# A change to a kernel

A Trainium2 kernel in raw Bass. Each change is traced through the code before it is run; then its result is given, and at the end why.

## The inputs

From the reference program:

~~~python
kernel_name = 'mk_macaron_d1_jaxref_r8_033e99'
~~~

The reference program's inputs, by name, type and shape:

~~~text
L0_attn_x: float32 [4, 1024, 128]
L0_attn_norm1_w: float32 [128]
L0_attn_in_proj_w: float32 [548, 128]
L0_attn_conv_w: float32 [288, 4]
L0_attn_conv_b: float32 [288]
L0_attn_A_log: float32 [4, 16]
L0_attn_dt_bias: float32 [4]
L0_attn_D: float32 [4]
L0_attn_out_proj_w: float32 [128, 256]
L0_attn_norm2_w: float32 [128]
L0_attn_gate_w: float32 [352, 128]
L0_attn_up_w: float32 [352, 128]
L0_attn_down_w: float32 [128, 352]
L0_ffn_sw1: float32 [128, 256]
L0_ffn_sw2: float32 [128, 256]
L0_ffn_sw3: float32 [256, 128]
L0_ffn_ew1: float32 [8, 128, 256]
L0_ffn_ew2: float32 [8, 128, 256]
L0_ffn_ew3: float32 [8, 256, 128]
L0_ffn_rw: float32 [128, 8]
L0_ffn_rb: float32 [8]
~~~

## The kernel

This version passes the check below. Parts that the changes do not touch are left out, as marked.

~~~python
import numpy as np
import concourse.bass as bass
from concourse import mybir
from contextlib import ExitStack
F32 = mybir.dt.float32
F32R = mybir.dt.float32r
U32 = mybir.dt.uint32
I16 = mybir.dt.int16
BF16 = mybir.dt.bfloat16
ALU = mybir.AluOpType
ACT = mybir.ActivationFunctionType
P = 128
TOK = 4096
BT = 512
NB = TOK // BT
TT = BT // P
HID = 256
NE = 8
WIDE = 2 * P
NT = 2 * TOK // WIDE + NE - 1
STRIDE = TOK + WIDE
DUMMY = NE * STRIDE
ROW = P + 2
# ... lines 24 to 33 stand in the diff
SEQ = TOK // NSEQ
SQ = SEQ // BT
DI = 256
NH = 4
DH = DI // NH
DS = 16
TAPS = 4
CH = 32
CT = P // CH
CB = BT // CH
FF = 352
FC = 3
RMS_EPS = 1e-6
IN_COLS = 2 * DI + 2 * DS + NH
ROUND = 1.5 * 2 ** 23
TWO_PI = 6.283185
LARGEST = 5e34
C_NORM1, C_NORM2, C_CONVB, C_CONVBC, C_ALOG, C_DTB, C_D, C_OFFC, C_OFFB, C_TAPBC = 0, 1, 2, 4, 5, 6, 7, 9, 10, 11
NCOL = 15
ARENA = 9219
class Steps:
    def __init__(self, eng, sem, per, turn):
        self.eng, self.sem, self.per, self.turn, self.k = eng, sem, per, turn, 0
    def step(self, instruction):
        self.k += 1
        instruction.then_inc(self.sem, 1)
    def settle(self):
        self.eng.wait_ge(self.sem, self.turn * self.per + self.k)
    def close(self):
        assert self.k == self.per, (self.k, self.per)
class Own:
    def __init__(self, eng, sem):
        self.eng, self.sem, self.k = eng, sem, 0
    def step(self, instruction):
        self.k += 1
        instruction.then_inc(self.sem, 1)
    def settle(self):
        self.eng.wait_ge(self.sem, self.k)
def macaron(nc, A, out):
    ctx = ExitStack()
    with ctx:
# ... lines 75 to 177 left out
        w_down = sb("w_down", [P, FC, P])
# ... lines 179 to 231 left out
        hf = part(1, [P, FC, BT])
# ... lines 233 to 270 left out
        logits_read = sem("logits_read")
# ... lines 272 to 277 left out
        rank_read = sem("rank_read")
# ... lines 279 to 310 left out
        (amv_ready, arstd_ready, zn_ready, zt_ps_ready, zt_ready, bc_ps_ready, dt_ps_ready, silu_bc_done,
         bct_ps_ready, bc_n2_ready, bc_norm_ready, bcn_ready, rep_ps_ready, softplus_parts, dt_ready, theta_ready,
         inv_ready, decay_args_ready, decays_ready, angle_in_ready, turns_ready, phase_c_ready, phase_b_ready,
         sine_c_done, sine_b_done, cf_ready, cfs_ready, bf_ready, cfx_ready, tm_ps_ready, tm_ready, gram_ps_ready,
         gram_ready, ds_ps_ready, state_ready, o_ps_ready, y_ready, mix_ps_ready, hmv_ready, hr_ready, hn_ready,
         hnt_ps_ready, hnt_ready, gate_ps_ready, up_ps_ready, silu_g_done, hf_ready, ffn_ps_ready, mixer_done,
# ... lines 317 to 324 left out
        u_ps_ready, z_ps_ready, silu_u_done, silu_z_done = ([sem(f"m_{n}{k}") for k in range(2)] for n in ("u_ps", "z_ps", "silu_u", "silu_z"))
        (bc_raw_ready, bc_conv_ready, bc_rep_ready, logs_ready, h_added, rep_c_read, rep_b_read, mix_read) = (
            sem("m_" + n) for n in ("bc_raw", "bc_conv", "bc_rep", "logs", "h_added", "rep_c_read", "rep_b_read", "mix_read"))
        def xt_slot(turn):
            return xt_at[turn % 4 if turn < NB + AHEAD else turn % 2]
# ... lines 330 to 332 left out
        def after(eng, semaphore, value):
            if not (isinstance(value, int) and value <= 0):
                eng.wait_ge(semaphore, value)
        def do(work, block, *which):
            if block:
                work(*block, *which)
        def early(block):
            return block if block and SQ * block[0] + block[1] < EARLY else None
# ... lines 341 to 355 left out
        def _(sp):
# ... lines 357 to 388 left out
            for call in range(2):
# ... lines 390 to 397 left out
                sp.wait_ge(b_ps_ready, 2 * (NB, NB + AHEAD)[call])
# ... lines 399 to 446 left out
        def pool_mixer(pool, ffn_own):
# ... lines 448 to 516 left out
                pool.wait_ge(decays_ready, 3 * n + 3)
                pool.tensor_tensor(cfs[:, q, :].rearrange("p (t j c) -> p t j c", t=TT, j=CT),
                                   t6[q].rearrange("p (t j c) -> p t j c", t=TT, j=CT),
                                   to_chunk.broadcast_to([P, TT, CT, CH]), ALU.mult).then_inc(cfs_ready, 1)
            def gated_output(b, q, i):
                n = SQ * b + q
                at = slice(2 * i * P, 2 * (i + 1) * P)
                pool.wait_ge(oy_ready, 2 * n + i + 1)
                pool.wait_ge(silu_z_done[0], n + 1)
                pool.wait_ge(silu_z_done[1], n + 1)
                pool.tensor_tensor(zs[:, q, :, at], zs[:, q, :, at], us[:, q, :, at], ALU.mult).then_inc(y_ready, 1)
            def tail(b, q):
                pool.wait_ge(hmv_ready, SQ * b + q + 1)
                pool.tensor_tensor(hsm[:, 2, :], hsm[:, 1, :], minus_half[:, 0, :], ALU.pow).then_inc(hr_ready, 1)
            def h_norm(b, q):
                n = SQ * b + q
                pool.wait_ge(hr_ready, n + 1)
                after(pool, hnt_ps_ready, n)
                for t in range(TT):
                    r = pool.tensor_scalar(hn[:, t, :], hb[:, t, :], hsm[:, 2, t:t + 1], None, ALU.mult)
                r.then_inc(hn_ready, 1)
            def h_add(b, q):
                n = SQ * b + q
                pool.wait_ge(hmv_ready, n + 1)
                at = slice(n * TT, (n + 1) * TT)
                pool.tensor_tensor(x[:, at, :], x[:, at, :], hb, ALU.add).then_inc(h_added, 1)
            def dt_sum(b, q):
                n = SQ * b + q
                pool.wait_ge(softplus_parts, n + 1)
                pool.tensor_tensor(t1[q], t0[q], t1[q], ALU.add).then_inc(dt_ready, 1)
            def angle_in(b, q):
                pool.wait_ge(inv_ready, SQ * b + q + 1)
                pool.tensor_tensor(t2[q], t2[q], t4[q], ALU.mult).then_inc(angle_in_ready, 1)
            def route_rstd(b, q):
                n = SQ * b + q
                if n == 0:
                    pool_rows_again(pool)
                pool_rstd(pool, ffn_own, NB + n)
            def route_scatter(b, q, k):
                pool_scatter(pool, NB + SQ * b + q, (2 * k, 2 * k + 1))
            def body(at):
# ... lines 558 to 566 stand in the diff
                do(c_relative, at(-4))
# ... lines 568 to 577 stand in the diff
            pool.iota(iota[:, :], pattern=[[0, TT], [1, NE]], base=0, channel_multiplier=0,
                      allow_small_or_imprecise_dtypes=True).then_inc(route_const, 1)
            pool.iota(rows[:, :, P + 1].rearrange("p (n t) -> p n t", t=TT), pattern=[[2 * BT, NB], [2, TT]], base=0, channel_multiplier=2 * TT,
                      allow_small_or_imprecise_dtypes=True).then_inc(route_const, 1)
            pool.iota(region[:, :], pattern=[[STRIDE, NE]], base=0, channel_multiplier=0,
                      allow_small_or_imprecise_dtypes=True).then_inc(route_const, 1)
            pool.iota(base[:, 0, :], pattern=[[STRIDE, NE]], base=0, channel_multiplier=0,
                      allow_small_or_imprecise_dtypes=True).then_inc(route_const, 1)
            pool.iota(tile_iota[:, :], pattern=[[1, NT]], base=0, channel_multiplier=0,
                      allow_small_or_imprecise_dtypes=True).then_inc(route_const, 1)
            pool.iota(tile_row[:, :], pattern=[[WIDE, NT]], base=0, channel_multiplier=0,
                      allow_small_or_imprecise_dtypes=True).then_inc(route_const, 1)
            pool.memset(fill[:, :, 0:P], 0.0).then_inc(route_const, 1)
            pool.memset(fill[:, :, P:P + 1], -1.0).then_inc(route_const, 1)
            pool.memset(fill[:, :, P + 1:P + 2], float(4 * TOK)).then_inc(route_const, 1)
            pool.memset(ones[:, :], 1.0).then_inc(rank_const, 1)
            pool.memset(earlier[:, :], 1.0).then_inc(rank_const, 1)
            pool.wait_ge(rank_const, 2)
            pool.affine_select(out=earlier[:, :], in_=earlier[:, :], compare_op=ALU.is_gt, fill=0.0, base=0,
                               pattern=[[1, P]], channel_multiplier=-1).then_inc(rank_const, 1)
        def pool_rstd(pool, own, turn, blocks=1):
            at = slice(turn % NB, turn % NB + blocks)
            pool.wait_ge(mv_ready, turn + blocks)
            own.step(pool.tensor_scalar(var_eps[:, at, :], mv[:, at, :, 1], LN_EPS, None, ALU.add))
            own.settle()
            pool.tensor_tensor(rstd[:, at, :], var_eps[:, at, :], minus_half[:, 0:blocks, :], ALU.pow).then_inc(rstd_ready, blocks)
        def pool_scatter(pool, turn, which=range(2 * TT)):
            n = turn % NB
            pool.wait_ge(pos_ready, turn + 1)
            for i in which:
                if NB <= turn < NB + PACED and i % 2 == 0:
                    pool.wait_ge(scattered, 16 * (turn * 2 * TT + i))
                pool.indirect_dma_start(xs, bass.IndirectOffsetOnAxis(pos[:, n, i:i + 1], 0),
                                        rows[:, n * TT + i % TT, :], None).then_inc(scattered, 16)
        def pool_rows_again(pool):
            pool.wait_ge(combined, NB)
            pool.iota(rows[:, :, P + 1].rearrange("p (n t) -> p n t", t=TT), pattern=[[2 * BT, NB], [2, TT]], base=0, channel_multiplier=2 * TT,
                      allow_small_or_imprecise_dtypes=True).then_inc(tokens_again, 1)
        def pool_answers(pool, call, p):
            pair = call * NT + p
            pool.wait_ge(dest_ready, pair + 1)
# ... lines 619 to 624 left out
        def pool_ffn(pool, own, call):
# ... lines 626 to 637 left out
            else:
                for n in range(EARLY, NB):
# ... lines 640 to 659 left out
        def act_mixer(act):
# ... lines 661 to 702 left out
            def silu_z(b, q, k):
# ... lines 704 to 706 left out
                act.activation(zs[:, q, k, :], pb["z"][k], ACT.Silu).then_inc(silu_z_done[k], 1)
# ... lines 708 to 771 left out
            def tm_copy(b, q, k):
# ... lines 773 to 776 left out
                act.activation(tm[:, k % 2, :], pb["tm"][k][:, 0:DI + P], ACT.Copy).then_inc(tm_ready, 1)
            def hnt_copy(b, q):
                n = SQ * b + q
                act.wait_ge(hnt_ps_ready, n + 1)
                after(act, up_ps_ready, FC * n)
                act.activation(hnt, pb["hnt"], ACT.Copy, scale=col[:, C_NORM2:C_NORM2 + 1]).then_inc(hnt_ready, 1)
            def silu_gate(b, q, c):
                n = SQ * b + q
                rows = slice(0, min(P, FF - c * P))
                act.wait_ge(gate_ps_ready, FC * n + c + 1)
# ... lines 787 to 805 left out
            def body(at):
# ... lines 807 to 830 left out
                do(route_copy, early(at(-9)))
# ... lines 832 to 847 left out
        def act_xt(act, turn):
            act.wait_ge(xt_ps_ready, turn + 1)
            if turn >= NB + AHEAD:
# ... lines 851 to 878 left out
            if p >= 2:
                act.wait_ge(hid_e_done, turn - 1)
            act.activation(silu_a[:, p % 2, :], ps_pair[p % 2][:, 0, :], ACT.Silu).then_inc(silu_e_done, 1)
        def act_finish(act, n):
            act.wait_ge(block_in[n], 16 * 3)
            for t in range(TT):
                second = y_in[1][:, n, t, P:2 * P]
                r = act.activation(second, second, ACT.Copy, scale=share[:, 1, n * TT + t:n * TT + t + 1])
            r.then_inc(second_scaled, 1)
        def act_ffn(act):
            act_xt(act, 0)
            act_xt(act, 1)
            act.wait_ge(shared_in, 48)
            act.activation(w_shared_down[:, :, :], w_shared_down[:, :, :], ACT.Copy, scale=0.5).then_inc(shared_down_ready, 1)
            for n in range(NB + 1):
                if n:
                    act_silu(act, n - 1, 0)
                if n + 2 < NB:
                    act_xt(act, n + 2)
                if n:
                    act_silu(act, n - 1, 1)
                if n < NB:
                    act_w_hi(act, n)
            act_mixer_const(act)
            act_experts(act, 0)
        def act_ffn_again(act):
            act_xt(act, NB)
            act_xt(act, NB + 1)
            for n in range(AHEAD):
                act_silu(act, NB + n, 0)
                if EARLY + n < NB:
                    act_route_xt(act, EARLY + n, ps_t)
                act_silu(act, NB + n, 1)
                if n + 2 < AHEAD:
                    act_xt(act, NB + n + 2)
            act_experts(act, 1)
        def act_late(act):
            act_xt(act, NB + AHEAD)
            act_xt(act, NB + AHEAD + 1)
            for n in range(AHEAD, NB):
                act_silu(act, NB + n, 0)
# ... lines 920 to 928 stand in the diff
            which = which_table(mybir.EngineType.Activation, 0)
            act_choose(act, call, 0, which)
            act_choose(act, call, 1, which)
            act_tanh(act, call)
            act_split(act, call, 0)
            act_split(act, call, 1)
            for p in range(-1, NT):
                if p + 1 < NT:
                    act_silu_e(act, call, p + 1)
                if p + 3 < NT:
                    act_split(act, call, p + 3)
                if 2 <= p + 3 < NT:
                    if (p + 3) % GROUP == 0:
                        which += which_table(mybir.EngineType.Activation, p + 3)
                    act_choose(act, call, p + 3, which)
        @block.scalar
        def _(act):
            act_ffn(act)
            act.wait_ge(mixer_const, MIXER_CONST)
            act_mixer(act)
            act_ffn_again(act)
            act_late(act)
        def dve_mixer_const(dve):
            dve.wait_ge(conv_in, 32)
            for k in range(TAPS):
                r = dve.tensor_tensor(w_tap[:, k, :], taps_in[:, k, 0:DI], columns_in[:, DI:2 * DI], ALU.mult)
            r.then_inc(mixer_const_dve, 1)
        def dve_mixer(dve, combine, ffn_own):
            own = Own(dve, own_dve_front)
            def step(instruction):
                own.step(instruction)
                own.settle()
            def chunks(t):
                return t.rearrange("p (c n) -> p c n", c=CB)
            def tile_chunks(t):
                return t.rearrange("p (t j c) -> p t j c", t=TT, j=CT)
            def flat(small):
                return small[:, :, :].rearrange("p t j -> p (t j)")
            def spread(small):
                return small.rearrange("p (c a) -> p c a", a=1).broadcast_to([P, CB, CH])
# ... lines 969 to 1107 left out
            def mixed(b, q):
# ... lines 1109 to 1111 left out
                dve.tensor_tensor(hb, hb, pb["mix"].rearrange("p (t d) -> p t d", t=TT), ALU.add).then_inc(mix_read, 1)
                dve.wait_ge(mix_read, n + 1)
# ... lines 1114 to 1117 left out
                for t in range(TT):
                    r = dve.bn_aggr(hmv[:, t, :], hstats[:, t, :])
                step(r)
                step(dve.tensor_tensor(hsm[:, 0, :], hmv[:, :, 0], hmv[:, :, 0], ALU.mult))
                dve.scalar_tensor_tensor(hsm[:, 1, :], hsm[:, 0, :], RMS_EPS, hmv[:, :, 1], ALU.add, ALU.add).then_inc(hmv_ready, 1)
            def ffn_hidden(b, q, c):
                n = SQ * b + q
                rows = slice(0, min(P, FF - c * P))
                dve.wait_ge(up_ps_ready, FC * n + c + 1)
                dve.wait_ge(silu_g_done, FC * n + c + 1)
                dve.tensor_tensor(hf[rows, c, :], hf[rows, c, :], pb["up"][c][rows], ALU.mult).then_inc(hf_ready, 1)
            def ffn_add(b, q):
                n = SQ * b + q
                dve.wait_ge(ffn_ps_ready, n + 1)
                dve.wait_ge(h_added, n + 1)
                dve.tensor_tensor(x_block(b, q), x_block(b, q), pb["down"].rearrange("p (t d) -> p t d", t=TT),
                                  ALU.add).then_inc(mixer_done, 1)
            def route_stats(b, q):
                n = SQ * b + q
                dve.wait_ge(mixer_done, n + 1)
                dve_stats(dve, ffn_own, NB + n)
            def route_rows(b, q):
                dve_norm(dve, NB + SQ * b + q)
            def route_choice(b, q):
                dve_route(dve, ffn_own, NB + SQ * b + q, pb["rl"])
            def route_places(b, q):
                dve_places(dve, ffn_own, NB + SQ * b + q, pb["rk"])
            def body(at):
                do(b_between, at(-4))
                do(route_stats, at(-7))
                do(ffn_hidden, at(-6), 0)
                do(ffn_hidden, at(-6), 1)
                do(mixed, at(-5))
                do(ffn_hidden, at(-6), 2)
                do(state_update, at(-5), 3)
                do(stats_of, at(3))
                do(route_rows, not_last(at(-7)))
                do(gram_copy, at(-4), 0)
                do(bc_squares, at(-3))
                do(gram_copy, at(-4), 1)
                do(combined_block, at(4))
# ... lines 1159 to 1172 stand in the diff
                do(log_sums, at(-2))
                do(c_features, at(-3))
                do(b_features, at(-3))
                do(b_diagonal, at(-3))
            dve.wait_ge(mixer_const, MIXER_CONST)
            in_order(body)
        def dve_w_lo(dve, e):
            dve.wait_ge(w_hi_ready, e + 1)
            dve.tensor_tensor(up_lo[:, e, :], w_raw[:, e, :], up_hi[:, e, :].bitcast(F32), ALU.subtract).then_inc(w_lo_ready, 1)
        def block_tiles(n):
            return slice(n * TT, (n + 1) * TT)
        def dve_stats(dve, own, turn):
            for t in range(TT):
                r = dve.bn_stats(stats[:, turn % NB, t, :], x[:, turn % NB * TT + t, :])
            own.step(r)
            own.settle()
            for t in range(TT):
                r = dve.bn_aggr(mv[:, turn % NB, t, :], stats[:, turn % NB, t, :])
            r.then_inc(mv_ready, 1)
        def dve_norm(dve, turn):
            dve.wait_ge(mv_ready, turn + 1)
            dve.wait_ge(rstd_ready, turn + 1)
            if turn == NB:
                dve.wait_ge(tokens_again, 1)
            for t in range(TT):
                at = turn % NB * TT + t
                r = dve.tensor_scalar(rows[:, at, 0:P], x[:, at, :], mv[:, turn % NB, t, 0:1], rstd[:, turn % NB, t:t + 1],
                                      ALU.subtract, ALU.mult)
            r.then_inc(rows_ready, 1)
        def dve_route(dve, own, turn, answers=ps_r):
            n = turn % NB
            dve.wait_ge(logits_ps_ready, turn + 1)
            dve.tensor_tensor(logits[:, :, :], answers[:, 0:TT * NE].rearrange("p (t e) -> p t e", t=TT),
                              rb[:, :].rearrange("p (a e) -> p a e", a=1).broadcast_to([P, TT, NE]),
                              ALU.add).then_inc(logits_read, 1)
            dve.wait_ge(logits_read, turn + 1)
            for t in range(TT):
                r = dve.max(top[:, t, :], logits[:, t, :])
            own.step(r)
            own.settle()
            for t in range(TT):
# ... lines 1214 to 1228 left out
        def dve_places(dve, own, turn, answers=ps_k):
# ... lines 1230 to 1234 left out
            dve.tensor_tensor(base[:, n + 1, :], base[:, n, :], answers[:, TT * NE:TT * NE + NE], ALU.add).then_inc(rank_read, 1)
# ... lines 1236 to 1242 left out
        def dve_tiles(dve, own, call):
            dve.wait_ge(rank_read, NB * (call + 1))
# ... lines 1245 to 1330 left out
        def dve_ffn(dve, own):
            def arrived(n):
                dve.wait_ge(block_in[n], 16)
            arrived(0)
            dve_stats(dve, own, 0)
            dve_norm(dve, 0)
            arrived(1)
            dve_stats(dve, own, 1)
            dve.wait_ge(small_in, 32)
            dve.wait_ge(route_const, ROUTE_CONST)
            dve_route(dve, own, 0)
            dve_norm(dve, 1)
            dve_places(dve, own, 0)
            for m in (2, 3):
                arrived(m)
                dve_stats(dve, own, m)
            dve_route(dve, own, 1)
            arrived(4)
            dve_stats(dve, own, 4)
            dve_places(dve, own, 1)
            for m in range(5, NB):
                arrived(m)
                dve_stats(dve, own, m)
            dve_norm(dve, 2)
            dve_w_lo(dve, 0)
            for n in range(1, NB + 2):
                if n + 2 < NB:
                    dve_norm(dve, n + 2)
                if n + 1 < NB:
                    dve_route(dve, own, n + 1)
                if n <= NB:
                    dve_hid(dve, n - 1, 0)
                if n + 1 < NB:
                    dve_places(dve, own, n + 1)
                if n + 2 == NB:
                    dve_tiles(dve, own, 0)
                if n <= NB:
                    dve_hid(dve, n - 1, 1)
                if n >= 2:
                    dve_shared(dve, n - 2)
                if n < NB:
                    dve_w_lo(dve, n)
            dve_mixer_const(dve)
            dve_experts(dve, own, 0)
        def dve_ffn_again(dve, own):
            dve.wait_ge(mixer_done, NB)
            for n in range(AHEAD + 1):
                if n < AHEAD:
                    dve_hid(dve, NB + n, 0)
                if 1 <= n <= NB - EARLY:
                    dve_places(dve, own, NB + EARLY + n - 1)
                if n < AHEAD:
                    dve_hid(dve, NB + n, 1)
                if n == 0:
                    dve_norm(dve, NB + NB - 1)
                if n:
                    dve_shared(dve, NB + n - 1)
                if n < NB - EARLY:
                    dve_route(dve, own, NB + EARLY + n)
                if n == NB - EARLY:
                    dve_tiles(dve, own, 1)
            dve_experts(dve, own, 1)
        def dve_late(dve, n):
            for k in range(2):
                if n < NB:
                    dve_hid(dve, NB + n, k)
            if n > AHEAD:
                dve_shared(dve, NB + n - 1)
        def dve_experts(dve, own, call):
            dve.wait_ge(which_ready, call + 1)
            which = which_table(mybir.EngineType.DVE, 0)
            dve.wait_ge(w_lo_ready, NE)
            dve_choose(dve, call, 0, which)
            dve_choose(dve, call, 1, which)
            dve_gates(dve, own, call)
            dve_split(dve, call, 0)
            dve_split(dve, call, 1)
            for p in range(-1, NT):
                if p + 1 < NT:
                    dve_hid_e(dve, call, p + 1)
                if p >= 0:
                    dve_answer(dve, call, p)
                if p + 3 < NT:
                    dve_split(dve, call, p + 3)
                if 2 <= p + 3 < NT:
                    if (p + 3) % GROUP == 0:
                        which += which_table(mybir.EngineType.DVE, p + 3)
                    dve_choose(dve, call, p + 3, which)
            own.settle()
        @block.vector
        def _(dve):
            own = Own(dve, own_dve)
            dve_ffn(dve, own)
            dve_mixer(dve, lambda n: dve_combine(dve, own, 0, n), own)
            dve_ffn_again(dve, own)
            dve_late(dve, AHEAD)
            for n in range(NB):
                if AHEAD + n < NB:
                    dve_late(dve, AHEAD + n + 1)
                dve_finish(dve, own, n)
        def pe_mixer_const(pe):
            pe.wait_ge(mixer_const, MIXER_CONST)
            pe.wait_ge(mixer_const_dve, 1)
            pe.wait_ge(mixer_const_act, 2)
            pe.wait_ge(wm_in, 96)
        def pe_mixer(pe):
            def transposes(target, source):
                for t in range(TT):
                    r = pe.transpose(target[:, t * P:(t + 1) * P], source(t), ident[:, :])
                return r
            def projected(target, weights, taps):
                for k in range(taps):
                    shift = k if taps > 1 else TAPS - 1
                    r = pe.matmul(target, weights(k), zt[:, shift:shift + BT], start=(k == 0), stop=(k == taps - 1))
                return r
            def z_features(b, q):
                n = SQ * b + q
                pe.wait_ge(zn_ready, n + 1)
                after(pe, zt_ready, 2 * (n - 1) + 2)
                after(pe, gram_ready, TT * (n - 2) + 1)
                transposes(pb["zt"], lambda t: zn[:, t, :]).then_inc(zt_ps_ready, 1)
            def project_dt(b, q):
                n = SQ * b + q
                pe.wait_ge(zt_ready, 2 * n + 2)
                after(pe, silu_u_done[1], n)
                after(pe, state_ready, TT * (n - 2) + 1)
                projected(pb["dt"], lambda tap: w_dt, 1).then_inc(dt_ps_ready, 1)
            def project_u(b, q, k):
                n = SQ * b + q
                pe.wait_ge(zt_ready, 2 * n + 2)
                if k == 0:
                    after(pe, silu_u_done[0], n)
                    after(pe, state_ready, TT * (n - 2) + 2)
                    after(pe, hnt_ready, n - 2)
                if k == 1:
                    after(pe, dt_read, n + 1)
                    after(pe, rep_c_read, n)
                projected(pb["u"][k], lambda tap: w_tap[:, tap, k * P:(k + 1) * P], TAPS).then_inc(u_ps_ready[k], 1)
            def project_z(b, q, k):
                n = SQ * b + q
                pe.wait_ge(zt_ready, 2 * n + 2)
                if k == 0:
                    after(pe, silu_z_done[0], n)
                    after(pe, tm_ready, TT * (n - 2) + 4)
                    after(pe, hf_ready, FC * (n - 3) + 2)
                if k == 1:
                    after(pe, silu_z_done[1], n)
                    after(pe, mix_read, n - 1)
                projected(pb["z"][k], lambda tap: w_z[:, k * P:(k + 1) * P], 1).then_inc(z_ps_ready[k], 1)
            def project_bc(b, q):
                n = SQ * b + q
                pe.wait_ge(zt_ready, 2 * n + 2)
                after(pe, bc_n2_ready, n)
                after(pe, rx_ready, min(n - 4, EARLY))
                for t in range(TT):
                    r = pe.matmul(pb["bc"][t * 2 * DS:(t + 1) * 2 * DS, 0:TAPS - 1 + P], w_bc[:, :],
                                  zt[:, t * P:t * P + TAPS - 1 + P], start=True, stop=True)
                r.then_inc(bc_ps_ready, 1)
            def bc_tokens(b, q):
                n = SQ * b + q
                pe.wait_ge(silu_bc_done, n + 1)
                after(pe, bc_raw_ready, n + 1)
                after(pe, rep_b_read, n)
                after(pe, hf_ready, FC * (n - 3) + 3)
                pe.transpose(pb["bct"][:, 0:P], bc_silu[:, :], ident[:, :]).then_inc(bct_ps_ready, 1)
            def bc_features(b, q):
                n = SQ * b + q
                pe.wait_ge(bc_rep_ready, n + 1)
                after(pe, dt_read, min(n + 2, NB))
                after(pe, bc_raw_ready, min(n + 2, NB))
                after(pe, mixer_done, n - 2)
                after(pe, rx_ready, min(n - 3, EARLY))
                transposes(pb["rep_b"], lambda t: bc_rep[:, 2 * t].rearrange("p r n -> p (r n)"))
                transposes(pb["rep_c"], lambda t: bc_rep[:, 2 * t + 1].rearrange("p r n -> p (r n)")).then_inc(rep_ps_ready, 1)
            def token_major(b, q, k):
                n = SQ * b + q
                if k == 0:
                    pe.wait_ge(bf_ready, n + 1)
                    pe.wait_ge(silu_u_done[0], n + 1)
                    pe.wait_ge(silu_u_done[1], n + 1)
                if k == 2:
                    after(pe, silu_z_done[1], min(n + 2, NB))
# ... lines 1513 to 1519 stand in the diff
                if k == 1:
                    after(pe, state_ready, TT * (n - 1) + 3)
                    after(pe, hf_ready, FC * (n - 2) + 1)
                for p in range(2):
                    pe.transpose(pb["tm"][k][:, p * P:(p + 1) * P], us[:, q, p, k * P:(k + 1) * P], ident[:, :])
                pe.transpose(pb["tm"][k][:, DI:DI + P], bf[:, k, (CT - 1) * P:CT * P], ident[:, :]).then_inc(tm_ps_ready, 1)
            def make_gram(b, q, k):
                n = SQ * b + q
                if k == 0:
                    pe.wait_ge(bf_ready, n + 1)
                    pe.wait_ge(cfx_ready, NH * n + NH)
                if k == 1:
                    after(pe, silu_u_done[0], min(n + 2, NB))
                    after(pe, hnt_ready, n - 1)
                if k == 2:
                    after(pe, tm_ready, TT * n + 2)
                if k == 3:
                    after(pe, state_ready, TT * (n - 1) + 4)
                if k == 0:
                    after(pe, zt_ready, min(2 * (n + 1) + 2, 2 * NB))
                    after(pe, oy_ready, 2 * (n - 1) + 2)
                    after(pe, silu_g_done, FC * (n - 2) + 3)
                for j in range(CT):
                    r = pe.matmul(pb["gram"][k][:, j * P:(j + 1) * P], bf[:, k, j * P:(j + 1) * P],
                                  cfx[:, k, j * P:(j + 1) * P], start=True, stop=True)
                r.then_inc(gram_ps_ready, 1)
            def state_sum(b, q, k):
                n = SQ * b + q
                pe.wait_ge(tm_ready, TT * n + k + 1)
                if k == 0:
                    after(pe, tm_ready, TT * n + 1)
                if k == 1:
                    after(pe, gram_ready, TT * n + 2)
                if k == 2:
                    after(pe, gram_ready, TT * n + 3)
                if k == 3:
                    after(pe, gram_ready, TT * n + 4)
                    after(pe, silu_g_done, FC * (n - 1) + 1)
                pe.matmul(pb["ds"][k][:, 0:DI], tm[:, k % 2, DI:], tm[:, k % 2, 0:DI], start=True,
                          stop=True).then_inc(ds_ps_ready, 1)
            def outputs(b, q, k):
                n = SQ * b + q
                tile = TT * n + k
                pe.wait_ge(tm_ready, tile + 1)
                pe.wait_ge(gram_ready, tile + 1)
                if k == 0:
                    pe.wait_ge(cfs_ready, n + 1)
                if k or q:
                    pe.wait_ge(state_ready, tile)
                else:
                    pe.wait_ge(state_clear, b + 1)
                if k % 2 == 0:
                    after(pe, oy_ready, 2 * n + k // 2)
                if k == 0:
                    after(pe, zt_ready, min(2 * (n + 2) + 2, 2 * NB))
                    after(pe, gram_ready, TT * n + 1)
                for p in range(2):
                    at = slice(p * 2 * P + (k % 2) * P, p * 2 * P + (k % 2 + 1) * P)
                    pe.matmul(pb["o"][:, at], state[:, k % 2, p * P:(p + 1) * P], cfs[:, q, k * P:(k + 1) * P],
                              start=True, stop=False)
                    for i in range(2):
                        h = 2 * p + i
                        r = pe.matmul(pb["o"][i * DH:(i + 1) * DH, at], tm[:, k % 2, h * DH:(h + 1) * DH],
                                      gram[:, k % 2, :, h, :], start=False, stop=True)
                r.then_inc(o_ps_ready, 1)
            def out_project(b, q):
# ... lines 1586 to 1592 stand in the diff
                        r = pe.matmul(pb["mix"][:, at], zs[:, q, k, at], w_out[:, k, :], start=(k == 0), stop=(k == 1))
                r.then_inc(mix_ps_ready, 1)
            def h_features(b, q):
                n = SQ * b + q
                pe.wait_ge(hn_ready, n + 1)
                after(pe, state_ready, min(TT * (n + 1) + 2, TT * NB))
                after(pe, hnt_ready, n)
                transposes(pb["hnt"], lambda t: hn[:, t, :]).then_inc(hnt_ps_ready, 1)
            def gate_up(b, q, c):
                n = SQ * b + q
                m = min(P, FF - c * P)
                pe.wait_ge(hnt_ready, n + 1)
                if c == 0:
                    after(pe, gram_ready, min(TT * (n + 1) + 4, TT * NB))
                    after(pe, state_ready, min(TT * (n + 1) + 3, TT * NB))
                    after(pe, state_ready, TT * n + 4)
                    after(pe, hf_ready, FC * (n - 1) + 1)
                if c == 1:
# ... lines 1611 to 1617 stand in the diff
                    after(pe, rx_ready, min(n - 1, EARLY))
                    after(pe, hf_ready, FC * (n - 1) + 3)
                pe.matmul(pb["gate"][c][0:m], w_gate[:, c * P:c * P + m], hnt, start=True, stop=True).then_inc(gate_ps_ready, 1)
                pe.matmul(pb["up"][c][0:m], w_up[:, c * P:c * P + m], hnt, start=True, stop=True).then_inc(up_ps_ready, 1)
            def down(b, q):
                n = SQ * b + q
                pe.wait_ge(hf_ready, FC * n + FC)
                after(pe, dt_read, min(n + 5, NB))
                after(pe, state_ready, min(TT * (n + 2) + 1, TT * NB))
                after(pe, mixer_done, n)
                for t in range(TT):
                    at = slice(t * P, (t + 1) * P)
                    for c in range(FC):
                        m = min(P, FF - c * P)
                        r = pe.matmul(pb["down"][:, at], hf[0:m, c, at], w_down[0:m, c, :], start=(c == 0), stop=(c == FC - 1))
                r.then_inc(ffn_ps_ready, 1)
            def route_xt(b, q):
                n = SQ * b + q
                after(pe, bc_n2_ready, min(n + 5, NB))
                after(pe, hf_ready, min(FC * (n + 1) + 3, FC * NB))
# ... lines 1638 to 1655 stand in the diff
                do(make_gram, at(-5), 3)
# ... lines 1657 to 1662 stand in the diff
                do(project_bc, at(-3))
# ... lines 1664 to 1670 stand in the diff
                do(gate_up, at(-6), 0)
                do(gate_up, at(-6), 1)
                do(project_u, at(-3), 0)
                do(out_project, at(-5))
                do(project_u, at(-3), 1)
                do(gate_up, at(-6), 2)
                do(project_z, at(-3), 0)
                do(state_sum, at(-5), 3)
                do(make_gram, at(-4), 0)
                do(token_major, at(-4), 0)
                do(project_z, at(-3), 1)
                do(token_major, at(-4), 1)
                do(bc_tokens, at(-3))
            in_order(body)
        def pe_xt(pe, turn):
            pe.wait_ge(rows_ready, turn + 1)
            after(pe, xt_ready, turn)
            for t in range(TT):
                r = pe.transpose(ps_t[:, t * P:(t + 1) * P], rows[:, turn % NB * TT + t, 0:P], ident[:, :])
            r.then_inc(xt_ps_ready, 1)
        def pe_route_xt(pe, n, answers):
            pe.wait_ge(rows_ready, NB + n + 1)
            for t in range(TT):
                r = pe.transpose(answers[:, t * P:(t + 1) * P], rows[:, n * TT + t, 0:P], ident[:, :])
            r.then_inc(rx_ps_ready, 1)
        def pe_route_logits(pe, n, answers):
            pe.wait_ge(rx_ready, n + 1)
            for t in range(TT):
                r = pe.matmul(answers[:, t * NE:(t + 1) * NE], xr[:, t * P:(t + 1) * P], rw[:, :], start=True, stop=True)
            r.then_inc(logits_ps_ready, 1)
        def pe_logits(pe, turn):
            pe.wait_ge(xt_ready, turn + 1)
            after(pe, logits_read, turn)
            for t in range(TT):
                r = pe.matmul(ps_r[:, t * NE:(t + 1) * NE], xt_at[turn % 4][:, t * P:(t + 1) * P], rw[:, :], start=True, stop=True)
            r.then_inc(logits_ps_ready, 1)
        def pe_rank(pe, turn, answers=ps_k):
            pe.wait_ge(chosen_ready, turn + 1)
            m = chosen[:, turn % 2, :]
            pe.matmul(answers[:, 0:TT * NE], earlier[:, :], m, start=True, stop=False)
            for t in range(1, TT):
# ... lines 1712 to 1768 left out
        def pe_ffn(pe):
# ... lines 1770 to 1775 left out
            for n in range(NB + 1):
# ... lines 1777 to 1783 left out
                if n + 1 < NB:
                    pe.wait_ge(rank_read, n + 1)
# ... lines 1786 to 1794 left out
        def pe_ffn_again(pe):
            pe.wait_ge(mixer_done, NB)
            pe.wait_ge(rank_read, NB + EARLY)
            pe_xt(pe, NB)
            pe_xt(pe, NB + 1)
            for n in range(AHEAD + 1):
                late = EARLY + n
                if n < AHEAD:
# ... lines 1803 to 1806 left out
                if 0 <= n - 1 < NB - EARLY:
                    pe.wait_ge(rank_read, NB + late - 1)
                    pe_rank(pe, NB + late - 1)
                if n < AHEAD:
                    pe_up(pe, NB + n, 1)
                if late < NB:
                    pe.wait_ge(logits_read, NB + late)
                    pe_route_logits(pe, late, ps_r)
                if n + 2 < AHEAD:
# ... lines 1816 to 1821 left out
        def pe_late(pe):
            pe.wait_ge(answer_ready, 2 * NT)
            pe_xt(pe, NB + AHEAD)
            pe_xt(pe, NB + AHEAD + 1)
            for n in range(AHEAD, NB + 1):
# ... lines 1827 to 1831 left out
                if n > AHEAD:
                    pe_down(pe, NB + n - 1)
        def pe_experts(pe, call):
            pe.wait_ge(which_ready, call + 1)
            which = which_table(mybir.EngineType.PE, 0)
            pe.wait_ge(shared_added, (NB, NB + AHEAD)[call])
# ... lines 1838 to 1896 left out
~~~

## The check

Each version is built for the chip and then run in the instruction-level simulator with its race detector on. The run must end, and the outputs must be finite and agree with the reference within bounds. A version can fail by a data race, a semaphore race, a deadlock, NaN or inf, wrong values, a read of memory that it has not written, or a refusal by the build. The simulator fills memory that was never written with NaN and refuses most reads of bytes that still belong to an earlier tile.

## Change 1, to the kernel above

~~~diff
--- before.py
+++ after.py
@@ -24,10 +24,10 @@
 XIN = 4
 YRING = 4
 GROUP = 16
-EARLY = 5
+EARLY = 7
 PACED = 3
 BACK = (4, NB)
-LATE = 2
+LATE = 4
 AHEAD = NB - LATE
 LN_EPS = 1e-5
 NSEQ = 4
@@ -558,9 +558,9 @@
                 do(bc_conv, at(-3))
                 do(gated_output, at(-5), 1)
                 do(norms, at(-1))
-                do(route_scatter, early(at(-9)), 0)
+                do(route_scatter, early(at(-8)), 0)
                 do(route_rstd, at(-7))
-                do(route_scatter, early(at(-9)), 1)
+                do(route_scatter, early(at(-8)), 1)
                 do(angle_in, at(-3))
                 do(log_refs, at(-3))
                 do(bc_norms, at(-3))
@@ -568,10 +568,10 @@
                 do(tail, at(-5))
                 do(h_norm, at(-5))
                 do(h_add, at(-5))
-                do(route_scatter, early(at(-9)), 2)
+                do(route_scatter, early(at(-8)), 2)
                 do(dt_sum, at(-2))
                 do(bc_spread, at(-3))
-                do(route_scatter, early(at(-9)), 3)
+                do(route_scatter, early(at(-8)), 3)
                 do(gated_output, at(-4), 0)
             in_order(body)
         def pool_route_const(pool):
@@ -920,9 +920,7 @@
                 act_silu(act, NB + n, 1)
                 if n + 2 < NB:
                     act_xt(act, NB + n + 2)
-                if n > AHEAD:
-                    act_finish(act, n - AHEAD - 1)
-            for n in range(LATE - 1, NB):
+            for n in range(NB):
                 act_finish(act, n)
         def act_experts(act, call):
             act.wait_ge(which_ready, call + 1)
@@ -1159,14 +1157,14 @@
                 do(state_update, at(-4), 0)
                 do(phase_sums, at(-3))
                 do(sine_args_c, at(-3))
-                do(route_choice, early(at(-8)))
+                do(route_choice, early(at(-7)))
                 do(gram_copy, at(-4), 2)
                 do(state_update, at(-4), 1)
                 do(bc_normed, at(-3))
                 do(outputs, at(-4), 0)
                 do(gram_copy, at(-4), 3)
                 do(state_update, at(-4), 2)
-                do(route_places, early(at(-8)))
+                do(route_places, early(at(-7)))
                 do(ffn_add, at(-6))
                 do(sine_args_b, at(-3))
                 do(outputs, at(-4), 1)
@@ -1513,7 +1511,7 @@
                     after(pe, mix_read, n)
                 if k == 3:
                     after(pe, silu_z_done[0], min(n + 2, NB))
-                    after(pe, logits_read, NB + min(n - 3, EARLY))
+                    after(pe, logits_read, NB + min(n - 2, EARLY))
                 if k == 0:
                     after(pe, silu_u_done[1], min(n + 2, NB))
                     after(pe, rep_c_read, n + 1)
@@ -1586,7 +1584,7 @@
                 n = SQ * b + q
                 pe.wait_ge(y_ready, 2 * n + 2)
                 after(pe, tm_ready, TT * n + 3)
-                after(pe, rank_read, NB + min(n - 3, EARLY))
+                after(pe, rank_read, NB + min(n - 2, EARLY))
                 for t in range(TT):
                     at = slice(t * P, (t + 1) * P)
                     for k in range(2):
@@ -1611,7 +1609,7 @@
                     after(pe, oy_ready, min(2 * (n + 1) + 2, 2 * NB))
                     after(pe, tm_ready, min(TT * (n + 1) + 4, TT * NB))
                     after(pe, silu_g_done, FC * (n - 1) + 3)
-                    after(pe, logits_read, NB + min(n - 2, EARLY))
+                    after(pe, logits_read, NB + min(n - 1, EARLY))
                 if c == 2:
                     after(pe, silu_g_done, FC * n + 2)
                     after(pe, rep_b_read, min(n + 3, NB))
@@ -1638,18 +1636,17 @@
                 pe_route_xt(pe, n, pb["rx"])
             def route_logits(b, q):
                 n = SQ * b + q
-                after(pe, silu_z_done[0], min(n + 6, NB))
-                after(pe, hf_ready, min(FC * (n + 2) + 2, FC * NB))
+                after(pe, silu_z_done[0], min(n + 5, NB))
+                after(pe, hf_ready, min(FC * (n + 1) + 2, FC * NB))
                 pe_route_logits(pe, n, pb["rl"])
             def route_rank(b, q):
                 n = SQ * b + q
-                after(pe, tm_ready, min(TT * (n + 4) + 3, TT * NB))
-                after(pe, mix_read, min(n + 4, NB))
+                after(pe, tm_ready, min(TT * (n + 3) + 3, TT * NB))
+                after(pe, mix_read, min(n + 3, NB))
                 pe_rank(pe, NB + n, pb["rk"])
             def body(at):
                 do(make_gram, at(-5), 1)
                 do(state_sum, at(-5), 0)
-                do(route_logits, early(at(-9)))
                 do(z_features, at(-3))
                 do(token_major, at(-5), 2)
                 do(make_gram, at(-5), 2)
@@ -1657,6 +1654,7 @@
                 do(route_xt, early(at(-8)))
                 do(project_dt, at(-3))
                 do(outputs, at(-5), 0)
+                do(route_logits, early(at(-8)))
                 do(state_sum, at(-5), 1)
                 do(outputs, at(-5), 1)
                 do(down, at(-7))
@@ -1664,7 +1662,7 @@
                 do(state_sum, at(-5), 2)
                 do(token_major, at(-5), 3)
                 do(h_features, at(-6))
-                do(route_rank, early(at(-9)))
+                do(route_rank, early(at(-8)))
                 do(outputs, at(-5), 2)
                 do(outputs, at(-5), 3)
                 do(bc_features, at(-4))
~~~

### Trace

Step 1. The hunks in order.
- Constants: EARLY 5→7, LATE 2→4. With NB = 8, AHEAD goes from 6 to 4.
- Pool body: `route_scatter` moves from at(-9) to at(-8), four calls.
- `act_late`: the `act_finish` call inside the block loop is removed, and all eight finishes now follow the loop.
- DVE body: `route_choice` and `route_places` go from at(-8) to at(-7).
- PE `token_major` k=3, `out_project` and `gate_up` c=1: the `logits_read`/`rank_read` waits are raised by one block.
- PE `route_logits`, `route_rank`: the waits on `silu_z_done[0]`, `hf_ready`, `tm_ready` and `mix_read` use n one lower.
- PE body: `route_logits` moves from the third place at(-9) to after `outputs(-5,0)` at(-8). `route_rank` moves from at(-9) to at(-8).

Step 2. Shapes: TOK = 4096, BT = 512, NB = 8, TT = 4, SQ = 2. EARLY = 7 routes blocks 0..6 inside the mixer and leaves block 7 to `ffn_again`. Second-call turns 8..11 belong to `ffn_again` and 12..15 to the late part. Buffer shapes that depend on these constants are not visible.

Step 3. Do the shifted PE waits still match? In PE step s the old `route_logits` had n = s-9 and waited for `silu_z_done[0]` at n+6 = s-3. The new one has n = s-8 and waits at n+5 = s-3. For `hf_ready` the old value is 3(s-7)+2 and the new one is 3(s-7)+2. For `route_rank`, `tm_ready` is 4(s-5)+3 in both, and `mix_read` is s-5 in both. These close by equality.

Step 4. Is `pb["rl"]` protected from the next writers? `gate_up(-6)` c=1 has n = s-6 and waits `logits_read` at 8+(s-7), which covers block s-8, whose logits were issued earlier in the same step. `token_major(-5)` k=3 waits 8+(s-5-2), the same value. `out_project` waits `rank_read` at 8+(s-7), and `route_rank(s-8)` precedes it. In the last steps n = 7 gives min(6, 7) = 6, so no clip bites. These waits cover the reuse.

Step 5. Is there a cycle from DVE `route_choice` at(-7)? In DVE step s-1 it handles block s-8 and waits for PE `route_logits(s-8)` in PE step s. PE items before that need `state_ready` 4(s-5)+1 (`project_dt`), which is `state_update(-4,0)` in DVE step s-1, ahead of `route_choice`. `route_xt` needs `bc_n2_ready` s-3 and `hf_ready` 3(s-7)+3, produced by `bc_squares` and `ffn_hidden` early in DVE step s-1. `token_major(-5,2)` needs `mixed` of block s-6, which is older. No cycle shows on these lines.

Step 6. `route_logits(s-8)` waits `rx_ready` s-7, from Act `do(route_copy, early(at(-9)))`, which is Act step s+1. The passing `project_bc(-3)` in PE step s already waits `rx_ready` min(s-7, EARLY), three items later than the new place. Only `state_sum(-5,1)`, `outputs(-5,1)` and `down(-7)` lie between. Whether an Act line ahead of `route_copy` needs one of these is in left-out lines. For block 6 the Act copy needs step 15, and the range of `in_order` is also left out. Both points remain open.

Step 7. Pool: `route_scatter(s-8)` in pool step s waits `pos_ready` 8+(s-8)+1, from `route_places` in DVE step s-1. Before, block s-9 came from DVE step s-1 too. The relative place is unchanged.

Step 8. `ffn_again` with AHEAD = 4: `dve_norm` turn 15 and `dve_route` turn 15 at n=0, then `dve_places` turn 15 and `dve_tiles` at n=1. PE has late = 7 at n=0 with `logits_read` ≥ 15, met by the early block 6, and its rank comes at n=1 with `rank_read` ≥ 15, met likewise. Act does `act_route_xt(7)` at n=0. Counts agree.

Step 9. The late part. Act now runs: xt 12, xt 13, silu 12, xt 14, silu 13, xt 15, silu 14, silu 15, then `act_finish(0)`, which is the first `.then_inc(second_scaled, 1)`. The DVE program is not changed: `dve_late(dve, AHEAD)` is hid 12. Then for n=0, `if AHEAD + n < NB` (4 < 8) gives `dve_late(5)`: hid 13 and shared 12, followed by `dve_finish(0)`. At n=1 come `dve_late(6)` (hid 14, shared 13) and `dve_finish(1)`. At n=2 comes hid 15.

Question: can `dve_finish(0)` complete before Act has passed silu 15? Its body is left out. `act_finish` scales `y_in[1][:, n, t, P:2P]` by the second share and signals `second_scaled`. The DVE finish for the same n is the natural consumer of those bytes, so it has to wait for `second_scaled` ≥ 1.

Step 10. Can Act reach silu 15 while DVE stands in `dve_finish(0)`? DVE has by then done only hid 12 and 13. Silu (15,k) needs the PE up projection (15,k), two halves per turn. The expert path shows two pairs, `ps_pair[p % 2]`, and two `silu_a` slots, with `if p >= 2: act.wait_ge(hid_e_done, turn - 1)`. With two halves per block, half k of turn 15 reuses the slot that half k of turn 14 left, so it needs `dve_hid(14,k)`. That sits in `dve_late(6)`, behind `dve_finish(0)` on the in-order DVE queue. The body of `act_silu` is not visible, but two slots per engine imply this wait.

Step 11. The loop closes: DVE `dve_finish(0)` → `second_scaled` ≥ 1 → Act `act_finish(0)` after silu 15 → slot free after hid 14 → DVE `dve_late(6)` after `dve_finish(0)`. The Trainium skill's TensorE and PSUM pages say ScalarE and VectorE queues are strict FIFO, so neither engine can skip ahead.

Step 12. Did the old values have this loop? AHEAD = 6: DVE ran hid 14, hid 15, then `dve_finish(0)`. Act ran silu 14, silu 15, then `act_finish(0)` in loop trip n=7. No late hid remained after the first finish, so there was no cycle. The removed `if n > AHEAD: act_finish(act, n - AHEAD - 1)` would have given finish(0) after silu 13 at LATE = 4, which matches the DVE interleaving. Its removal together with LATE = 4 breaks the match.

Step 13. Weighing. Buffer reuse in the mixer is covered by the shifted waits. The open Act `route_copy` points, if they fail, also end in a hang. The late-part cycle does not depend on timing: Act would hold all finishes until after silu 15 while DVE holds hid 14 behind finish 0. The remaining uncertainty is in the unseen bodies of `dve_finish` and `act_silu`. The forecast is a deadlock.

Verdict before the run: it deadlocks (chance of passing: 10 in 100).

### Result

The version deadlocked.

~~~text
DeadlockException: Deadlock detected!
simulate(): machine quiescent with 13 timeline(s) still parked — deadlock:
  Core 0: ACT waits for PE, PE waits for DVE, DVE waits for ACT.
  Core 0: ACT is stuck at I-4331 (EventSemaphore, just before kernel.py:847): rx_ps_ready (Sem139) is 7 and must be >= 8. PE I-12784 (Matmult, kernel.py:1692) would add 1, but comes 3 instructions after I-12781, where PE is stuck.
  Core 0: PE is stuck at I-12781 (Matmult, kernel.py:1692): rows_ready (Sem134) is 15 and must be >= 16. DVE I-8056 (TensorScalarPtr, kernel.py:1197) would add 1, but comes 6 instructions after I-8049, where DVE is stuck.
  Core 0: DVE is stuck at I-8049 (EventSemaphore, just before kernel.py:1274): silu_done (Sem149) is 17 and must be >= 18. ACT I-4335 (Activation, kernel.py:860) would add 1, but comes 3 instructions after I-4331, where ACT is stuck; 14 more instructions would add to it.
  Core 0: PL is stuck at I-2375 (RegisterMove, just before kernel.py:610): pos_ready (Sem146) is 15 and must be >= 16. DVE I-8089 (TensorCopy, kernel.py:1240) would add 1, but comes 27 instructions after I-8049, where DVE is stuck.
  Core 0: SP is stuck at I-522 (TensorLoad, kernel.py:349): pads_r
~~~

## Trying a fix

The message shows a cycle at the start of the second call. ACT waits in the `act_route_xt` of block 7 for `rx_ps_ready` 8. PE waits for `rows_ready` 16 = NB + 7 + 1. DVE waits in the second half of `dve_hid(8)` for `silu_done` 18, ahead of `dve_norm(15)`. ACT issues silu (8,1) only after `act_route_xt`. With EARLY 5, block 7 was transposed at n = 2; EARLY 7 brings it to n = 0. The repair must supply row 15 before any hid; moving the norm ahead of the loop keeps EARLY = 7. The message is cut at SP. The same kind of slip stands in `act_late`, as steps 9 to 12 found: DVE's finish 0 precedes hid 14, but ACT's finish 0 follows silu 15. The left-out bodies likely supply those waits. Restoring the interleaving there matches DVE at LATE = 4.

~~~diff
--- before.py
+++ after.py
@@ -921,5 +921,7 @@
                 if n + 2 < NB:
                     act_xt(act, NB + n + 2)
-            for n in range(NB):
+                if n > AHEAD:
+                    act_finish(act, n - AHEAD - 1)
+            for n in range(LATE - 1, NB):
                 act_finish(act, n)
         def act_experts(act, call):
@@ -1373,4 +1375,5 @@
         def dve_ffn_again(dve, own):
             dve.wait_ge(mixer_done, NB)
+            dve_norm(dve, NB + NB - 1)
             for n in range(AHEAD + 1):
                 if n < AHEAD:
@@ -1380,6 +1383,4 @@
                 if n < AHEAD:
                     dve_hid(dve, NB + n, 1)
-                if n == 0:
-                    dve_norm(dve, NB + NB - 1)
                 if n:
                     dve_shared(dve, NB + n - 1)
~~~

`dve_norm(15)` needs only `mv_ready` and `rstd_ready` 16 from the mixer, so `rows_ready` reaches 16 before DVE waits for a silu. PE and ACT then pass block 7. In the late part, ACT finishes 0, 1 and 2 follow silu 13, 14 and 15, and finishes 3 to 7 come last, matching DVE. The remaining risk is a race or an ordering in left-out waits that LATE = 4 upsets, such as buffer reuse in the experts; a pass is more likely than not. Chance of passing: 70 in 100.

The patched version passed the check.

The run confirms that the block 7 cycle is gone; the patched version was not run on a chip. Moving `dve_norm` cures it and adds no wait. "before any hid" is false: between the two halves of `dve_hid` for turn 8 would do. The late hunk guessed at left-out lines, was not tested alone, and gives up the deferral of ACT's finishes; issuing every `dve_late` before the first `dve_finish` would keep it.

## Why change 1 failed

The deciding rule comes from the code and message: an in-order engine cannot reach an increment placed behind its own stuck wait. The skill gives ScalarE and VectorE strict FIFO queues and matmuls program order, so a chip would hang too (not run). Before the change, trip 0 handled block 5, whose row came from the mixer, and the norm in trip 0 preceded block 7's turn at n = 2.

The trace in hindsight. Right outcome, wrong cause: steps 9 to 13 blame the late loop, but the run stopped earlier, in `ffn_again`. Step 8 is incomplete in "Counts agree": it checked `logits_read` and `rank_read` but not `rows_ready`. It also gave `dve_norm` as n = 0 without its place behind `dve_hid(8,1)`. The late cycle rests on the left-out bodies of `dve_finish` and `act_silu`; no run reached it. The patched version does not have it, since ACT's first finish comes before silu 14. Step 6's doubt over `route_copy` did not stop the failing run, which had already passed the mixer.

To carry over. When a constant such as EARLY moves which block a loop's first trip handles, recompute each engine's waits from trip 0 on, and check that the producer's increment does not stand behind a wait that needs, directly or through other engines, an instruction which the consumer reaches only after its own wait.
